# A change to a kernel

A Trainium2 kernel in raw Bass. Each change is traced through the code before it is run; then its result is given, and at the end why.

## The inputs

From the reference program:

~~~python
kernel_name = 'mk_vit_tower_postln_d1_tok_img768_r4_80e2cc'
~~~

The reference program's inputs, by name, type and shape:

~~~text
x: float32 [32, 3, 96, 96]
L0_tok_W: float32 [192, 768]
L0_tok_b: float32 [192]
L0_attn_qv_w: float32 [192, 384]
L0_attn_k_w: float32 [192, 192]
L0_attn_proj_w: float32 [192, 192]
L0_attn_proj_b: float32 [192]
L0_attn_ln_g: float32 [192]
L0_attn_ln_b: float32 [192]
L0_attn_fc1_w: float32 [192, 48]
L0_attn_fc1_b: float32 [48]
L0_attn_fc2_w: float32 [48, 24]
L0_attn_fc2_b: float32 [24]
L0_ffn_ln1_g: float32 [192]
L0_ffn_ln1_b: float32 [192]
L0_ffn_qkv_w: float32 [192, 576]
L0_ffn_qkv_b: float32 [576]
L0_ffn_proj_w: float32 [192, 192]
L0_ffn_proj_b: float32 [192]
L0_ffn_ln2_g: float32 [192]
L0_ffn_ln2_b: float32 [192]
L0_ffn_gate_w: float32 [192, 8]
L0_ffn_w1: float32 [8, 192, 768]
L0_ffn_b1: float32 [8, 768]
L0_ffn_w2: float32 [8, 768, 192]
L0_ffn_b2: float32 [8, 192]
~~~

## The kernel

This version passes the check below. Parts that the changes do not touch are left out, as marked.

~~~python
from contextlib import ExitStack
import concourse.bass as bass
from concourse import mybir
ALU = mybir.AluOpType
ACT = mybir.ActivationFunctionType
F32 = mybir.dt.float32
F16 = mybir.dt.float16
BF16 = mybir.dt.bfloat16
AX_X = mybir.AxisListType.X
B, N, C = 32, 36, 192
NREF = 10
BM = B - NREF
HEADS, HD = 12, 16
JB = 3
T = JB * N
NT = -(-B // JB)
NTOK = NT * T
MT = -(-BM // JB)
KF = 6
HF = C // 2
E1, E2 = C // 4, C // 8
STEPS = 3
EXP, HID = 8, 768
HJ = HID // 128
EPS = 1e-5
SCALE = float(HD) ** -0.5
COS_EPS = 1e-8
FIRST_REF = BM * N - (MT - 1) * T
LAST = B * N - (NT - 1) * T
CHUNKS = [(0, 4), (4, 4), (8, 3)]
P = 128
ET = B * N // P
EC = 3
NC = ET // EC
PASSES = ((0, 0), (0, 1), (1, 0))
PIECES = 3 + 3 * EXP
BAR = 2.0 ** 15
V_TOKB, V_APB, V_ALG, V_ALB, V_FPB = range(5)
G_DIFF, G_LN1, G_LN2 = range(3)
def vit_kernel(nc, d, out):
    with ExitStack() as ctx:
        def sb(name, shape, dt=F32):
            return ctx.enter_context(nc.sbuf_tensor(name, shape, dt))
        def sem(name):
            return ctx.enter_context(nc.semaphore(name))
        bank = [ctx.enter_context(nc.psum_tensor(f"bank{i}", [128, 512], F32)) for i in range(8)]
# ... lines 47 to 62 left out
        wvp = sb("wvph", [HF, 2, 2, C], F16), sb("wvpl", [HF, 2, 2, C], BF16)
        qkbm = sb("qkbm", [128, 2, 3, T])
# ... lines 65 to 69 left out
        ident = sb("ident", [P, P])
# ... lines 71 to 98 left out
        stage = spare[:, 4400:4400 + 2 * HJ * C].rearrange("p (b c) -> p b c", b=2)
        rm = sb("rm", [HF, 2, JB, HF])
        ocT = sb("ocT", [HF, 2, T])
        yb = sb("yb", [T, 2, C])
        stats = sb("stats", [P, 6])
        mv = sb("mv", [P, 4, 2])
        veps = sb("veps", [P, 1])
        nhalf = sb("nhalf", [P, 1])
# ... lines 107 to 109 left out
        h1 = xs
        hb = sb("hb", [T, 2, C])
        x1 = sb("x1", [T, 2, C])
        def at(place, n, rows, dt=F32):
            v = spare[0:rows, place:place + (n if dt == F32 else n // 2)]
            return v if dt == F32 else v.bitcast(dt)
# ... lines 116 to 118 left out
        aoTh = at(5328, 2 * T, HF, F16).rearrange("p (f t) -> p f t", f=2)
        aoTl = at(5436, 2 * T, HF, BF16).rearrange("p (f t) -> p f t", f=2)
        qkT = at(2592, 6 * T, 128).rearrange("p (a g t) -> p a g t", a=2, g=3)
        qkh = at(3240, 6 * T, 128, F16).rearrange("p (a g t) -> p a g t", a=2, g=3)
        qkl = at(3564, 6 * T, 128, BF16).rearrange("p (a g t) -> p a g t", a=2, g=3)
        v2h = at(3888, 2 * HEADS * (HD + 1), T, F16).rearrange("p (b u d) -> p b u d", b=2, u=HEADS)
        v2l = at(4092, 2 * HEADS * (HD + 1), T, BF16).rearrange("p (b u d) -> p b u d", b=2, u=HEADS)
        s_max = sb("s_max", [T, HEADS])
        prob = spare[0:T, 0:HEADS * T].rearrange("p (u m) -> p u m", u=HEADS)
        nmax = sb("nmax", [T, HEADS])
        prec = sb("prec", [T, HEADS])
# ... lines 130 to 132 left out
        base = sb("base", [T, 2, C])
        xn = sb("xn", [T, 2, C])
        xnT = hT
# ... lines 136 to 145 left out
        NH = 4
# ... lines 147 to 150 left out
        res_dram = nc.dram_tensor("res_dram", [NTOK, C], F32, kind="Internal").ap()
        SCR = MT
        scratch = nc.dram_tensor("scratch", [SCR, JB * HEADS * N * HD], F32, kind="Internal").ap()
# ... lines 154 to 157 left out
        ffn_in = sem("ffn_in")
        piece_in = [sem(f"piece_in{b}") for b in range(2)]
        base_stored = [sem(f"base_stored{b}") for b in range(2)]
        o_stored = [sem(f"o_stored{i}") for i in range(2)]
        oc_loaded = [sem(f"oc_loaded{i}") for i in range(4)]
        S = {}
        for name in ("tok_psum h_ready hT_psum hT_ready e1_psum e1_ready ex_psum sq_ready nrm_ready "
                     "exn_ready rb_psum cos_ready th_ready k_psum k_ready g_psum g_ready wqg_psum wqg_ready "
                     "xs_ready hm_ready xT_psum xT_ready qT_psum qv_psum qp_ready vm_ready qTm_ready r_psum rm_ready o_psum "
                     "o_ready ocT_psum ocT_ready y_psum y_read var_ready std_ready pool_chain "
                     "fb_psum fb_ready ones_ready x1_ready h1_ready x1T_psum x1T_ready x1h_ready qk_psum qk_ready v_psum v_ready vl_ready qkh_ready qkl_ready x1l_ready aol_ready vbh_ready "
                     "s_psum nmax_ready p_exp pT_psum pTh_ready pTl_ready ao_psum ao_ready aoT_psum aoT_ready pr_psum "
# ... lines 170 to 174 left out
        NI = STEPS * MT
        def weights(q, low):
            if q < 2:
                return wqk[low][:, q].rearrange("p k c -> p (k c)"), stage[0:HF, q % 2, 0:4 * C]
            if q == 2:
                return wvp[low][:].rearrange("p a k c -> p (a k c)"), stage[0:HF, q % 2, 0:4 * C]
            e, k = (q - 3) // 3, q % 3
            if k < 2:
                return (w1h, w1l)[low][:, e, k, :], stage[0:HF, q % 2, 0:HID]
            return (w2h, w2l)[low][:, e].rearrange("p j c -> p (j c)"), stage[:, q % 2, :]
        EARLY = ["vecs", "fc1", "fc1b", "fc2", "fc2b", "ident", "sel", "rowm", "kw", "wqT", "bdm"]
        DIFF = ["wq", "wqv", "colm", "wpa", "gains"]
        FFN = ["vbb", "qkbm", "gate", "b1", "b2", "iota8"]
# ... lines 188 to 239 left out
        def _(pe):
            def mm(o, l, r, start=True, stop=True):
                return nc.tensor.matmul(o, l, r, start=start, stop=stop)
            def turn(o, i):
                for f in range(2):
                    last = nc.tensor.transpose(o[:, f, :], i[:, f * HF:(f + 1) * HF], ident[0:T, 0:T])
                return last
            def halves(b):
                return bank[b][0:HF, 0:2 * T].rearrange("p (f t) -> p f t", f=2)
            halves2 = bank[0][0:HF, 2 * T:4 * T].rearrange("p (f t) -> p f t", f=2)
            def split_mm(o, left, right):
                n = len(left) * len(PASSES)
                for m, (k, (a, b)) in enumerate((k, ab) for k in range(len(left)) for ab in PASSES):
                    last = mm(o, left[k][a], right[k][b], m == 0, m == n - 1)
                return last
# ... lines 255 to 304 left out
            for i in range(NI + 5):
# ... lines 306 to 332 left out
                if 1 <= i <= NI:
                    pe.wait_ge(S["rm_ready"], q + 1)
                    pe.wait_ge(S["qTm_ready"], q + 1)
                    if q >= 1:
                        pe.wait_ge(S["o_ready"], q)
                    for f in range(2):
                        for j in range(JB):
                            last = mm(bank[5][0:T, f * HF:(f + 1) * HF], qTm[:, q % 2, f, j, :], rm[:, f, j, :], j == 0, j == JB - 1)
                    last.then_inc(S["o_psum"], 1)
                if i >= 5:
                    pe.wait_ge(S["ocT_ready"], p + 1)
                    if p >= 1:
                        pe.wait_ge(S["y_read"], p)
                    for k in range(2):
                        last = mm(bank[7][0:T, 0:C], ocT[:, k, :], wpa[:, k, :], k == 0, k == 1)
                    last.then_inc(S["y_psum"], 1)
            def to_columns(t):
                pe.wait_ge(S["x1_ready"], t + 1)
                turn(halves(0), x1[:, t % 2]).then_inc(S["x1T_psum"], 1)
            pe.wait_ge(ffn_in, 16 * len(FFN))
            pe.wait_ge(S["y_read"], NI)
            pe.wait_ge(S["vbh_ready"], 2)
            pe.wait_ge(S["high_ready"], PIECES)
            pe.wait_ge(S["low_ready"], PIECES)
            split_mm(bank[7][0:T, 0:C], [(vbh[:, k], vbl[:, k]) for k in range(2)],
                     [(wvp[0][:, 1, k], wvp[1][:, 1, k]) for k in range(2)]).then_inc(S["fb_psum"], 1)
            to_columns(0)
            for i in range(NT + 4):
                if i < NT:
                    pe.wait_ge(S["x1h_ready"], i + 1)
                    pe.wait_ge(S["x1l_ready"], i + 1)
                    if i >= 1:
                        pe.wait_ge(S["qk_ready"], 2 * i)
                    x = [(x1Th[:, i % 2, k], x1Tl[:, i % 2, k]) for k in range(2)]
                    for a in range(2):
                        if a == 1 and i >= 4:
                            pe.wait_ge(S["res_ready"], i - 3)
                        for g in range(3):
                            cols = slice(g * 128, (g + 1) * 128)
                            last = split_mm(bank[5 + a][:, g * T:(g + 1) * T], [(wqk[0][:, a, k, cols], wqk[1][:, a, k, cols]) for k in range(2)], x)
                        last.then_inc(S["qk_psum"], 1)
                if i >= 1:
                    pe.wait_ge(S["vl_ready"], min(i, NT))
                if i >= 5:
                    pe.wait_ge(S["xnT_ready"], i - 4)
                if i + 1 < NT:
                    to_columns(i + 1)
                if 0 <= i - 3 < NT:
                    t = i - 3
                    pe.wait_ge(S["ao_ready"], t + 1)
                    turn(halves2, ao[:, t % 2]).then_inc(S["aoT_psum"], 1)
                if 1 <= i <= NT:
                    t = i - 1
                    for r in range(4):
                        pe.wait_ge(S["p_exp"], 4 * t + r + 1)
                        for g in range(3):
                            last = nc.tensor.transpose(bank[1 + r][0:T, g * T:(g + 1) * T], prob[:, 3 * r + g, :], ident[0:T, 0:T])
                        last.then_inc(S["pT_psum"], 1)
                if 0 <= i - 2 < NT:
                    t = i - 2
                    pe.wait_ge(S["pTl_ready"], 4 * (t + 1))
                    pe.wait_ge(S["fb_ready"], 1)
                    if t >= 1:
                        pe.wait_ge(S["ao_ready"], t)
                    for hh in range(HEADS):
                        last = split_mm(bank[7][0:T, hh * (HD + 1):(hh + 1) * (HD + 1)], [(pTh[:, t % 2, hh], pTl[:, t % 2, hh])],
                                        [(v2h[:, t % 2, hh], v2l[:, t % 2, hh])])
                    last.then_inc(S["ao_psum"], 1)
                pe.wait_ge(S["x1T_ready"], min(i + 2, NT))
                if i >= 3:
                    pe.wait_ge(S["aol_ready"], min(i - 2, NT))
                if i < NT:
                    split_mm(bank[0][0:T, 0:C], x, [(wvp[0][:, 0, k], wvp[1][:, 0, k]) for k in range(2)]).then_inc(S["v_psum"], 1)
                if 0 <= i - 4 < NT:
                    t = i - 4
                    pe.wait_ge(S["xn_ready"], t + 1)
                    turn(halves2, xn[:, t % 2]).then_inc(S["xnT_psum"], 1)
                if 0 <= i - 3 < NT:
                    t = i - 3
                    pe.wait_ge(S["aoT_ready"], t + 1)
                    pe.wait_ge(S["aol_ready"], t + 1)
                    pe.wait_ge(S["qk_ready"], 2 * min(i + 1, NT))
                    if t >= 1:
                        pe.wait_ge(S["res_ready"], t)
                    split_mm(bank[6][0:T, 0:C], [(aoTh[:, k], aoTl[:, k]) for k in range(2)],
                             [(wvp[0][:, 1, k], wvp[1][:, 1, k]) for k in range(2)]).then_inc(S["pr_psum"], 1)
                if i < NT:
                    pe.wait_ge(S["qkh_ready"], 2 * (i + 1))
                    pe.wait_ge(S["qkl_ready"], 2 * (i + 1))
# ... lines 422 to 426 left out
                            last = split_mm(bank[1 + r][0:T, g * T:(g + 1) * T], [(qkh[rows, 0, g], qkl[rows, 0, g])],
                                            [(qkh[rows, 1, g], qkl[rows, 1, g])])
                    last.then_inc(S["s_psum"], 1)
            pe.wait_ge(S["xnT_ready"], NT)
            for t in range(ET):
                for k in range(2):
                    last = mm(bank[0][:, t * EXP:(t + 1) * EXP], xnT[:, k, t * P:(t + 1) * P], gate[:, k, :], k == 0, k == 1)
            last.then_inc(S["lg_psum"], 1)
            def first(i):
                e, c = i // NC, i % NC
                cols = slice(c * EC * P, (c + 1) * EC * P)
                for j in range(HJ):
                    m = i * HJ + j
                    if m >= 4:
                        pe.wait_ge(S["hid_ready"], m - 3)
                    for n, (k, (a, b)) in enumerate((k, ab) for k in range(2) for ab in PASSES):
                        last = mm(bank[2 + m % 4][:, 0:EC * P], (w1h, w1l)[a][:, e, k, j * P:(j + 1) * P], (xnh, xnl)[b][:, k, cols],
                                  n == 0, n == 5)
                    last.then_inc(S["hid_psum"], 1)
            def second(i):
                e, c = i // NC, i % NC
                pe.wait_ge(S["hidh_ready"], HJ * (i + 1))
# ... lines 449 to 479 left out
        def _(act):
            def copy(o, i):
                return nc.scalar.activation(o, i, ACT.Copy)
            def halves(b):
                return bank[b][0:HF, 0:2 * T].rearrange("p (f t) -> p f t", f=2)
# ... lines 485 to 502 left out
            def affine(o, i, which):
                for f in range(2):
                    last = nc.scalar.activation(o[:, f], i[:, f], ACT.Identity, scale=gains[:, which, 0, f:f + 1], bias=gains[:, which, 1, f:f + 1])
                return last
            for i in range(PIECES + 3):
# ... lines 508 to 527 left out
                if 5 <= i < NI + 5:
                    q = i - 5
                    act.wait_ge(S["ocT_psum"], q + 1)
                    if q >= 1:
                        act.wait_ge(S["y_psum"], q)
                    copy(ocT[:], halves(6)).then_inc(S["ocT_ready"], 1)
                if 1 <= i <= NI:
                    q = i - 1
                    act.wait_ge(S["o_psum"], q + 1)
                    if q >= 4:
                        act.wait_ge(oc_loaded[q % 4], 16 * (q // 4))
                    copy(osb[:, q % 4], bank[5][0:T, 0:C]).then_inc(S["o_ready"], 1)
                if 3 <= i < PIECES + 3:
                    q = i - 3
                    act.wait_ge(piece_in[q % 2], 16 * (q // 2 + 1))
                    copy(*weights(q, 0)).then_inc(S["high_ready"], 1)
            act.wait_ge(ffn_in, 16 * len(FFN))
            copy(vbh[:], vbb[:]).then_inc(S["vbh_ready"], 1)
            act.wait_ge(S["ones_ready"], 1)
            act.wait_ge(S["low_ready"], PIECES)
            def columns(t):
                act.wait_ge(S["x1T_psum"], t + 1)
                if t >= 1:
                    act.wait_ge(S["x1l_ready"], t)
                affine(x1T, halves(0), G_LN1).then_inc(S["x1T_ready"], 1)
                act.wait_ge(S["x1T_ready"], t + 1)
                if t >= 2:
                    act.wait_ge(S["v_psum"], t - 1)
                copy(x1Th[:, t % 2], x1T).then_inc(S["x1h_ready"], 1)
            columns(0)
            for i in range(NT + 4):
                if 1 <= i <= NT:
                    t = i - 1
                    if t >= 1:
                        act.wait_ge(S["pT_psum"], 4 * t)
                    for r in range(4):
                        act.wait_ge(S["nmax_ready"], 4 * t + r + 1)
                        for g in range(3):
                            hh = 3 * r + g
                            last = nc.scalar.activation(prob[:, hh, :], bank[1 + r][0:T, g * T:(g + 1) * T], ACT.Exp,
                                                        scale=SCALE, bias=nmax[:, hh:hh + 1])
                        last.then_inc(S["p_exp"], 1)
                if 0 <= i - 3 < NT:
                    act.wait_ge(S["aoT_psum"], i - 2)
                if i + 1 < NT:
                    columns(i + 1)
                if 0 <= i - 3 < NT:
                    if i >= 4:
                        act.wait_ge(S["pr_psum"], i - 3)
                    copy(aoTh, halves2).then_inc(S["aoT_ready"], 1)
                if i < NT:
                    for a in range(2):
                        act.wait_ge(S["qk_ready"], 2 * i + a + 1)
                        if i >= 1 and a == 0:
                            act.wait_ge(S["s_psum"], i)
                        copy(qkh[:, a], qkT[:, a]).then_inc(S["qkh_ready"], 1)
                if 1 <= i <= NT:
                    t = i - 1
                    if t >= 2:
                        act.wait_ge(S["ao_psum"], t - 1)
                    for r in range(4):
                        act.wait_ge(S["pT_psum"], 4 * t + r + 1)
                        copy(pTh[:, t % 2, 3 * r:3 * r + 3, :].rearrange("p a b -> p (a b)"), bank[1 + r][0:T, 0:3 * T]).then_inc(S["pTh_ready"], 1)
                if 0 <= i - 4 < NT:
                    t = i - 4
                    act.wait_ge(S["xnT_psum"], t + 1)
                    affine(xnT[:, :, t * T:(t + 1) * T], halves2, G_LN2).then_inc(S["xnT_ready"], 1)
                if i < NT:
                    act.wait_ge(S["v_psum"], i + 1)
                    if i >= 2:
                        act.wait_ge(S["ao_psum"], i - 1)
                    copy(v2h[:, i % 2, :, 0:HD], bank[0][0:T, 0:C].rearrange("p (u d) -> p u d", u=HEADS)).then_inc(S["v_ready"], 1)
            def hidden(i0, i1):
                for i in range(i0, i1):
                    e = i // NC
                    for j in range(HJ):
                        m = i * HJ + j
                        act.wait_ge(S["hid_psum"], m + 1)
                        if m >= NH:
                            act.wait_ge(S["hidl_ready"], m - NH + 1)
                        nc.scalar.activation(hidf[:, m % NH], bank[2 + m % 4][:, 0:EC * P], ACT.Gelu, bias=b1[:, e, j:j + 1]).then_inc(S["hid_ready"], 1)
            act.wait_ge(S["gex_in"], 1)
            nc.scalar.activation(vv[:, 3, :], vv[:, 2, :], ACT.Exp).then_inc(S["gex_ready"], 1)
            hidden(0, 1)
            for c in range(3):
                act.wait_ge(S["gT_psum"], c + 1)
                n = min(4, ET - 4 * c)
                copy(gT[:, 4 * c:4 * c + n, :].rearrange("p a b -> p (a b)"), bank[0][0:EXP, 0:n * P]).then_inc(S["gT_ready"], 1)
            hidden(1, NC * EXP)
        @block.vector
        def _(dve):
            V = nc.vector
# ... lines 620 to 622 left out
            def link(ins):
                chain[0] += 1
                ins.then_inc(S["dve_chain"], 1)
                dve.wait_ge(S["dve_chain"], chain[0])
            def vec(v):
                return vecs[:, v, :]
            def moments(x):
                if n_ln[0]:
                    dve.wait_ge(S["var_ready"], n_ln[0])
                link(V.bn_stats(stats[0:x.shape[0]], x))
                n_ln[0] += 1
                V.bn_aggr(mv[0:x.shape[0], (n_ln[0] - 1) % 4], stats[0:x.shape[0]]).then_inc(S["var_ready"], 1)
                return n_ln[0] - 1
            def centred(o, x, n, r=rstd):
                rows = x.shape[0]
                return V.tensor_scalar(o, x, mv[0:rows, n % 4, 0:1], r[0:rows, n % 4:n % 4 + 1], ALU.subtract, ALU.mult)
            dve.wait_ge(early_in, 16 * len(EARLY))
            for t in range(NT):
                dve.wait_ge(S["tok_psum"], t + 1)
                V.tensor_tensor(h[:, t], bank[t % 2][0:T, 0:C], vec(V_TOKB), ALU.add).then_inc(S["h_ready"], 1)
            dve.wait_ge(S["ex_psum"], 1)
            link(V.tensor_tensor(ex[:], bank[7][0:T, 0:NT * E2].rearrange("p (t e) -> p t e", t=NT),
                                 fc2b[:, None, :].broadcast_to([T, NT, E2]), ALU.add))
            link(V.tensor_tensor(exs[:], ex[:], ex[:], ALU.mult))
            V.tensor_reduce(nrm[:], exs[:], AX_X, ALU.add).then_inc(S["sq_ready"], 1)
            dve.wait_ge(S["g_psum"], 1)
            V.tensor_tensor(gbd[:], bank[2][0:HF, 0:C].rearrange("p (f c) -> p f c", f=2),
# ... lines 650 to 655 left out
            link(V.reciprocal(nrm[:], nrm[:]))
            V.tensor_tensor(ex[:], ex[:], nrm[:, :, None].broadcast_to([T, NT, E2]), ALU.mult).then_inc(S["exn_ready"], 1)
            dve.wait_ge(S["rb_psum"], 1)
            dve.wait_ge(S["exn_ready"], 1)
            link(V.tensor_copy(rb[:], bank[6][0:T, 0:E2]))
            link(V.tensor_tensor(exs[:, 0:MT], ex[:, 0:MT], rb[:, None, :].broadcast_to([T, MT, E2]), ALU.mult))
            V.tensor_reduce(cosm[:], exs[:, 0:MT], AX_X, ALU.add).then_inc(S["cos_ready"], 1)
            dve.wait_ge(S["th_ready"], 1)
            link(V.tensor_scalar(mask[:], th[:], 0.5, 0.5, ALU.mult, ALU.add))
            link(V.tensor_tensor(mask[:, MT - 1:MT], mask[:, MT - 1:MT], rowm[:, 0:1], ALU.mult))
            link(V.tensor_scalar(mask2[:], mask[:], -1.0, 2.0, ALU.mult, ALU.add))
            for t in range(MT):
                V.tensor_scalar(xs[:, t], h[:, t], mask[:, t:t + 1], None, ALU.mult).then_inc(S["xs_ready"], 1)
            for i in range(NI + 6):
                if i < NI:
                    dve.wait_ge(S["qT_psum"], i + 1)
                    if i >= 2:
                        dve.wait_ge(S["o_psum"], i - 1)
                    for f in range(2):
                        last = V.tensor_tensor(qTm[:, i % 2, f], bank[1][0:HF, f * T:(f + 1) * T][:, None, :].broadcast_to([HF, JB, T]), colm[:], ALU.mult)
                    last.then_inc(S["qTm_ready"], 1)
                if 1 <= i <= NI:
                    q = i - 1
                    dve.wait_ge(S["r_psum"], q + 1)
                    if q >= 1:
                        dve.wait_ge(S["o_psum"], q)
                    for f in range(2):
                        last = V.tensor_tensor(rm[:, f], bank[3 + f][0:HF, 0:JB * HF].rearrange("p (j c) -> p j c", j=JB),
                                               bdm[:, 0:1, :].broadcast_to([HF, JB, HF]), ALU.mult)
                    last.then_inc(S["rm_ready"], 1)
                if 5 <= i < NI + 5:
                    q = i - 5
# ... lines 688 to 708 left out
            V.tensor_tensor(fbias[:], bank[7][0:T, 0:C], vec(V_FPB), ALU.add).then_inc(S["fb_ready"], 1)
            dve.wait_ge(ffn_in, 16 * len(FFN))
            first = {}
            def combine(t):
                dve.wait_ge(S["hm_ready"], t + 1)
                if t < MT:
                    link(V.scalar_tensor_tensor(out=xs[:, t], in0=xs[:, t], scalar=mask[:, t:t + 1], in1=h[:, t], op0=ALU.mult, op1=ALU.add))
                first[t] = moments((xs if t < MT else h)[:, t])
            def normalise(t):
                dve.wait_ge(S["std_ready"], first[t] + 1)
                if t >= 2:
                    dve.wait_ge(S["x1T_psum"], t - 1)
                src = (xs if t < MT else h)[:, t]
                centred(x1[:, t % 2], src, first[t], rstd1).then_inc(S["x1_ready"], 1)
                centred(h1[:, t], src, first[t]).then_inc(S["h1_ready"], 1)
            def high(t):
                cols = slice(t * T, (t + 1) * T)
                dve.wait_ge(S["xnT_ready"], t + 1)
                V.tensor_copy(xnh[:, :, cols], xnT[:, :, cols]).then_inc(S["xnh_ready"], 1)
            def columns_low(t):
                dve.wait_ge(S["x1h_ready"], t + 1)
                V.tensor_tensor(x1Tl[:, t % 2], x1T, x1Th[:, t % 2], ALU.subtract).then_inc(S["x1l_ready"], 1)
            combine(0)
            normalise(0)
            columns_low(0)
            combine(1)
            normalise(1)
            combine(2)
            for i in range(NT + 4):
                if 1 <= i <= NT:
                    t = i - 1
                    dve.wait_ge(S["s_psum"], t + 1)
                    for r in range(4):
                        hs = slice(3 * r, 3 * r + 3)
                        link(V.tensor_reduce(s_max[:, hs], bank[1 + r][0:T, 0:3 * T].rearrange("p (u m) -> p u m", u=3), AX_X, ALU.max))
                        V.tensor_scalar(nmax[:, hs], s_max[:, hs], -SCALE, None, ALU.mult).then_inc(S["nmax_ready"], 1)
                if i < NT:
                    for a in range(2):
                        dve.wait_ge(S["qk_psum"], 2 * i + a + 1)
                        if i >= 1 and a == 0:
                            dve.wait_ge(S["qkh_ready"], 2 * i)
                            dve.wait_ge(S["qkl_ready"], 2 * i)
                        V.tensor_tensor(qkT[:, a].rearrange("p g t -> p (g t)"), bank[5 + a][:, 0:3 * T],
                                        qkbm[:, a].rearrange("p g t -> p (g t)"), ALU.add).then_inc(S["qk_ready"], 1)
                if i + 1 < NT:
                    columns_low(i + 1)
                if 0 <= i - 3 < NT:
                    t = i - 3
                    dve.wait_ge(S["aoT_ready"], t + 1)
                    V.tensor_tensor(aoTl, halves2, aoTh, ALU.subtract).then_inc(S["aol_ready"], 1)
                if 1 <= i <= NT:
                    t = i - 1
                    for r in range(4):
                        dve.wait_ge(S["pTh_ready"], 4 * t + r + 1)
                        hs = slice(3 * r, 3 * r + 3)
                        V.tensor_tensor(pTl[:, t % 2, hs].rearrange("p a b -> p (a b)"), bank[1 + r][0:T, 0:3 * T],
                                        pTh[:, t % 2, hs].rearrange("p a b -> p (a b)"), ALU.subtract).then_inc(S["pTl_ready"], 1)
                if 0 <= i - 2 < NT:
                    t = i - 2
                    dve.wait_ge(S["ao_psum"], t + 1)
                    if t >= 2:
                        dve.wait_ge(S["aoT_psum"], t - 1)
                    heads = bank[7][0:T, 0:HEADS * (HD + 1)].rearrange("p (u d) -> p u d", u=HEADS)
                    link(V.reciprocal(prec[:], heads[:, :, HD]))
                    V.tensor_tensor(ao[:, t % 2].rearrange("p (u d) -> p u d", u=HEADS), heads[:, :, 0:HD],
                                    prec[:, :, None].broadcast_to([T, HEADS, HD]), ALU.mult).then_inc(S["ao_ready"], 1)
                if i < NT:
                    dve.wait_ge(S["v_ready"], i + 1)
                    V.tensor_tensor(v2l[:, i % 2, :, 0:HD], bank[0][0:T, 0:C].rearrange("p (u d) -> p u d", u=HEADS),
                                    v2h[:, i % 2, :, 0:HD], ALU.subtract).then_inc(S["vl_ready"], 1)
                second = None
                if 0 <= i - 3 < NT:
                    t = i - 3
                    dve.wait_ge(S["pr_psum"], t + 1)
                    dve.wait_ge(S["hb_ready"], t + 1)
                    V.tensor_tensor(yb[:, t % 2], bank[6][0:T, 0:C], hb[:, t % 2], ALU.add).then_inc(S["res_ready"], 1)
                    dve.wait_ge(S["res_ready"], t + 1)
                    if t >= 2:
                        dve.wait_ge(S["base_ready"], t - 1)
                    second = moments(yb[:, t % 2])
                if i + 2 < NT:
                    normalise(i + 2)
                if i + 3 < NT:
                    combine(i + 3)
                if 0 <= i - 4 < NT:
                    high(i - 4)
                if second is not None:
                    t = i - 3
                    dve.wait_ge(S["std_ready"], second + 1)
                    if t >= 2:
                        dve.wait_ge(S["xnT_psum"], t - 1)
                    centred(xn[:, t % 2], yb[:, t % 2], second).then_inc(S["xn_ready"], 1)
            dve.wait_ge(S["lg_psum"], 1)
            link(V.tensor_copy(lg[:], bank[0][:, 0:ET * EXP].rearrange("p (t e) -> p t e", t=ET)))
            def wide(v):
                return v[:, :, None].broadcast_to([P, ET, EXP])
            def rows8(k):
                return iota8[:, k:k + 1, :].broadcast_to([P, ET, EXP])
# ... lines 807 to 824 left out
            def split(i):
                for j in range(HJ):
                    m = i * HJ + j
                    dve.wait_ge(S["hid_ready"], m + 1)
                    if i >= 2 and j == 0:
                        dve.wait_ge(S["ye_psum"], EC * (i - 1))
                    V.tensor_copy(hidh[:, i % 2, j], hidf[:, m % NH]).then_inc(S["hidh_ready"], 1)
                    dve.wait_ge(S["hidh_ready"], m + 1)
                    V.tensor_tensor(hidl[:, i % 2, j], hidf[:, m % NH], hidh[:, i % 2, j], ALU.subtract).then_inc(S["hidl_ready"], 1)
# ... lines 834 to 861 left out
        def _(pool):
            G = nc.gpsimd
            chain, n_ln = [0], [0]
            def link(ins):
                chain[0] += 1
                ins.then_inc(S["pool_chain"], 1)
                pool.wait_ge(S["pool_chain"], chain[0])
            def root(twice=False, rows=T):
                n = n_ln[0]
                k = slice(n % 4, n % 4 + 1)
                n_ln[0] += 1
                var = mv[0:rows, n % 4, 1:2]
                pool.wait_ge(S["var_ready"], n + 1)
                ve = veps[0:rows]
                link(G.tensor_scalar(ve, var, EPS, None, ALU.add))
                last = G.tensor_tensor(rstd[0:rows, k], ve, nhalf[0:rows], ALU.pow)
                if twice:
                    link(last)
                    link(G.tensor_tensor(ve, var, rstd[0:rows, k], ALU.mult))
                    link(G.tensor_tensor(ve, ve, rstd[0:rows, k], ALU.mult))
                    link(G.tensor_scalar(ve, ve, EPS, None, ALU.add))
                    link(G.tensor_tensor(ve, ve, nhalf[0:rows], ALU.pow))
                    last = G.tensor_tensor(rstd1[:, k], ve, rstd[0:rows, k], ALU.mult)
                last.then_inc(S["std_ready"], 1)
                pool.wait_ge(S["std_ready"], n + 1)
            link(G.memset(nhalf[:], -0.5))
            for i in range(5, PIECES + 3):
                if i < NI + 5:
                    root()
                if i < PIECES + 3:
                    for q in (range(i - 2) if i == 5 else (i - 3,)):
                        o, w = weights(q, 1)
                        pool.wait_ge(S["high_ready"], q + 1)
                        G.tensor_tensor(o, w, weights(q, 0)[0], ALU.subtract).then_inc(S["low_ready"], 1)
            for t in range(3):
                root(twice=True)
            def low(t):
                cols = slice(t * T, (t + 1) * T)
                pool.wait_ge(S["xnh_ready"], t + 1)
                G.tensor_tensor(xnl[:, :, cols], xnT[:, :, cols], xnh[:, :, cols], ALU.subtract).then_inc(S["xnl_ready"], 1)
            for i in range(NT + 4):
                if i < NT:
                    for a in range(2):
                        pool.wait_ge(S["qkh_ready"], 2 * i + a + 1)
                        if i >= 1 and a == 0:
                            pool.wait_ge(S["s_psum"], i)
                        G.tensor_tensor(qkl[:, a], qkT[:, a], qkh[:, a], ALU.subtract).then_inc(S["qkl_ready"], 1)
                if 0 <= i - 2 < NT:
                    t = i - 2
                    pool.wait_ge(S["h1_ready"], t + 1)
                    pool.wait_ge(S["fb_ready"], 1)
                    if t >= 2:
                        pool.wait_ge(S["res_ready"], t - 1)
                    G.tensor_tensor(hb[:, t % 2], h1[:, t], fbias[:], ALU.add).then_inc(S["hb_ready"], 1)
                if 0 <= i - 3 < NT:
                    root()
                    t = i - 3
                    pool.wait_ge(S["res_ready"], t + 1)
                    if t >= 2:
                        pool.wait_ge(base_stored[t % 2], 16 * (t // 2))
                    G.tensor_tensor(base[:, t % 2], yb[:, t % 2], h1[:, t], ALU.add).then_inc(S["base_ready"], 1)
                if i + 3 < NT:
                    root(twice=True)
                if 0 <= i - 4 < NT:
                    low(i - 4)
            for t in range(ET):
                root(rows=P)
def kernel(**inputs):
# ... lines 930 to 933 left out
    def halves(w):
        return w.reshape(2, HF, -1).transpose(1, 0, 2)
# ... lines 936 to 946 left out
    qkbm = np.zeros((2, 3, 4, 32, T), np.float32)
# ... lines 948 to 981 left out
    for name, v in data.items():
        v = np.ascontiguousarray(v, dtype=np.float32)
        arrays["in_" + name] = v
        aps[name] = nc.dram_tensor("in_" + name, v.shape, F32, kind="ExternalInput").ap()
    out = nc.dram_tensor("out", (B, N, C), F32, kind="ExternalOutput").ap()
# ... lines 987 to 990 left out
~~~

## The check

Each version is built for the chip and then run in the instruction-level simulator with its race detector on. The run must end, and the outputs must be finite and agree with the reference within bounds. A version can fail by a data race, a semaphore race, a deadlock, NaN or inf, wrong values, a read of memory that it has not written, or a refusal by the build. The simulator fills memory that was never written with NaN and refuses most reads of bytes that still belong to an earlier tile.

## Change 1, to the kernel above

~~~diff
--- before.py
+++ after.py
@@ -100,7 +100,7 @@
         rm = sb("rm", [HF, 2, JB, HF])
         ocT = sb("ocT", [HF, 2, T])
         yb = sb("yb", [T, 2, C])
-        stats = sb("stats", [P, 6])
+        stats = sb("stats", [P, 2, 6])
         mv = sb("mv", [P, 4, 2])
         veps = sb("veps", [P, 1])
         nhalf = sb("nhalf", [P, 1])
@@ -123,7 +123,6 @@
         qkl = at(3564, 6 * T, 128, BF16).rearrange("p (a g t) -> p a g t", a=2, g=3)
         v2h = at(3888, 2 * HEADS * (HD + 1), T, F16).rearrange("p (b u d) -> p b u d", b=2, u=HEADS)
         v2l = at(4092, 2 * HEADS * (HD + 1), T, BF16).rearrange("p (b u d) -> p b u d", b=2, u=HEADS)
-        s_max = sb("s_max", [T, HEADS])
         prob = spare[0:T, 0:HEADS * T].rearrange("p (u m) -> p u m", u=HEADS)
         nmax = sb("nmax", [T, HEADS])
         prec = sb("prec", [T, HEADS])
@@ -163,7 +162,7 @@
         S = {}
         for name in ("tok_psum h_ready hT_psum hT_ready e1_psum e1_ready ex_psum sq_ready nrm_ready "
                      "exn_ready rb_psum cos_ready th_ready k_psum k_ready g_psum g_ready wqg_psum wqg_ready "
-                     "xs_ready hm_ready xT_psum xT_ready qT_psum qv_psum qp_ready vm_ready qTm_ready r_psum rm_ready o_psum "
+                     "xs_ready hm_ready scaled xT_psum xT_ready qT_psum qv_psum qp_ready vm_ready qTm_ready r_psum rm_ready o_psum "
                      "o_ready ocT_psum ocT_ready y_psum y_read var_ready std_ready pool_chain "
                      "fb_psum fb_ready ones_ready x1_ready h1_ready x1T_psum x1T_ready x1h_ready qk_psum qk_ready v_psum v_ready vl_ready qkh_ready qkl_ready x1l_ready aol_ready vbh_ready "
                      "s_psum nmax_ready p_exp pT_psum pTh_ready pTl_ready ao_psum ao_ready aoT_psum aoT_ready pr_psum "
@@ -346,6 +345,7 @@
                     for k in range(2):
                         last = mm(bank[7][0:T, 0:C], ocT[:, k, :], wpa[:, k, :], k == 0, k == 1)
                     last.then_inc(S["y_psum"], 1)
+            values = bank[7][0:T, HEADS * (HD + 1):HEADS * (HD + 1) + C]
             def to_columns(t):
                 pe.wait_ge(S["x1_ready"], t + 1)
                 turn(halves(0), x1[:, t % 2]).then_inc(S["x1T_psum"], 1)
@@ -365,14 +365,19 @@
                         pe.wait_ge(S["qk_ready"], 2 * i)
                     x = [(x1Th[:, i % 2, k], x1Tl[:, i % 2, k]) for k in range(2)]
                     for a in range(2):
-                        if a == 1 and i >= 4:
-                            pe.wait_ge(S["res_ready"], i - 3)
                         for g in range(3):
                             cols = slice(g * 128, (g + 1) * 128)
                             last = split_mm(bank[5 + a][:, g * T:(g + 1) * T], [(wqk[0][:, a, k, cols], wqk[1][:, a, k, cols]) for k in range(2)], x)
                         last.then_inc(S["qk_psum"], 1)
-                if i >= 1:
-                    pe.wait_ge(S["vl_ready"], min(i, NT))
+                if 1 <= i <= NT:
+                    t = i - 1
+                    for r in range(4):
+                        pe.wait_ge(S["p_exp"], 4 * t + r + 1)
+                        for g in range(3):
+                            last = nc.tensor.transpose(bank[1 + r][0:T, g * T:(g + 1) * T], prob[:, 3 * r + g, :], ident[0:T, 0:T])
+                        last.then_inc(S["pT_psum"], 1)
+                if i >= 4:
+                    pe.wait_ge(S["res_ready"], min(i - 3, NT))
                 if i >= 5:
                     pe.wait_ge(S["xnT_ready"], i - 4)
                 if i + 1 < NT:
@@ -381,41 +386,22 @@
                     t = i - 3
                     pe.wait_ge(S["ao_ready"], t + 1)
                     turn(halves2, ao[:, t % 2]).then_inc(S["aoT_psum"], 1)
-                if 1 <= i <= NT:
-                    t = i - 1
-                    for r in range(4):
-                        pe.wait_ge(S["p_exp"], 4 * t + r + 1)
-                        for g in range(3):
-                            last = nc.tensor.transpose(bank[1 + r][0:T, g * T:(g + 1) * T], prob[:, 3 * r + g, :], ident[0:T, 0:T])
-                        last.then_inc(S["pT_psum"], 1)
                 if 0 <= i - 2 < NT:
                     t = i - 2
                     pe.wait_ge(S["pTl_ready"], 4 * (t + 1))
                     pe.wait_ge(S["fb_ready"], 1)
                     if t >= 1:
                         pe.wait_ge(S["ao_ready"], t)
+                    pe.wait_ge(S["vl_ready"], min(i, NT))
                     for hh in range(HEADS):
                         last = split_mm(bank[7][0:T, hh * (HD + 1):(hh + 1) * (HD + 1)], [(pTh[:, t % 2, hh], pTl[:, t % 2, hh])],
                                         [(v2h[:, t % 2, hh], v2l[:, t % 2, hh])])
                     last.then_inc(S["ao_psum"], 1)
-                pe.wait_ge(S["x1T_ready"], min(i + 2, NT))
-                if i >= 3:
-                    pe.wait_ge(S["aol_ready"], min(i - 2, NT))
                 if i < NT:
-                    split_mm(bank[0][0:T, 0:C], x, [(wvp[0][:, 0, k], wvp[1][:, 0, k]) for k in range(2)]).then_inc(S["v_psum"], 1)
-                if 0 <= i - 4 < NT:
-                    t = i - 4
-                    pe.wait_ge(S["xn_ready"], t + 1)
-                    turn(halves2, xn[:, t % 2]).then_inc(S["xnT_psum"], 1)
-                if 0 <= i - 3 < NT:
-                    t = i - 3
-                    pe.wait_ge(S["aoT_ready"], t + 1)
-                    pe.wait_ge(S["aol_ready"], t + 1)
-                    pe.wait_ge(S["qk_ready"], 2 * min(i + 1, NT))
-                    if t >= 1:
-                        pe.wait_ge(S["res_ready"], t)
-                    split_mm(bank[6][0:T, 0:C], [(aoTh[:, k], aoTl[:, k]) for k in range(2)],
-                             [(wvp[0][:, 1, k], wvp[1][:, 1, k]) for k in range(2)]).then_inc(S["pr_psum"], 1)
+                    pe.wait_ge(S["fb_ready"], 1)
+                    if i >= 1:
+                        pe.wait_ge(S["vl_ready"], i)
+                    split_mm(values, x, [(wvp[0][:, 0, k], wvp[1][:, 0, k]) for k in range(2)]).then_inc(S["v_psum"], 1)
                 if i < NT:
                     pe.wait_ge(S["qkh_ready"], 2 * (i + 1))
                     pe.wait_ge(S["qkl_ready"], 2 * (i + 1))
@@ -427,6 +413,19 @@
                             last = split_mm(bank[1 + r][0:T, g * T:(g + 1) * T], [(qkh[rows, 0, g], qkl[rows, 0, g])],
                                             [(qkh[rows, 1, g], qkl[rows, 1, g])])
                     last.then_inc(S["s_psum"], 1)
+                pe.wait_ge(S["x1T_ready"], min(i + 2, NT))
+                if i >= 3:
+                    pe.wait_ge(S["aol_ready"], min(i - 2, NT))
+                if 0 <= i - 4 < NT:
+                    t = i - 4
+                    pe.wait_ge(S["xn_ready"], t + 1)
+                    turn(halves2, xn[:, t % 2]).then_inc(S["xnT_psum"], 1)
+                if 0 <= i - 3 < NT:
+                    t = i - 3
+                    pe.wait_ge(S["aoT_ready"], t + 1)
+                    pe.wait_ge(S["aol_ready"], t + 1)
+                    split_mm(bank[0][0:T, 0:C], [(aoTh[:, k], aoTl[:, k]) for k in range(2)],
+                             [(wvp[0][:, 1, k], wvp[1][:, 1, k]) for k in range(2)]).then_inc(S["pr_psum"], 1)
             pe.wait_ge(S["xnT_ready"], NT)
             for t in range(ET):
                 for k in range(2):
@@ -540,6 +539,8 @@
                 if 3 <= i < PIECES + 3:
                     q = i - 3
                     act.wait_ge(piece_in[q % 2], 16 * (q // 2 + 1))
+                    if q == 0:
+                        act.wait_ge(S["scaled"], 1)
                     copy(*weights(q, 0)).then_inc(S["high_ready"], 1)
             act.wait_ge(ffn_in, 16 * len(FFN))
             copy(vbh[:], vbb[:]).then_inc(S["vbh_ready"], 1)
@@ -554,8 +555,9 @@
                 if t >= 2:
                     act.wait_ge(S["v_psum"], t - 1)
                 copy(x1Th[:, t % 2], x1T).then_inc(S["x1h_ready"], 1)
+            values = bank[7][0:T, HEADS * (HD + 1):HEADS * (HD + 1) + C]
             columns(0)
-            for i in range(NT + 4):
+            for i in range(NT + 5):
                 if 1 <= i <= NT:
                     t = i - 1
                     if t >= 1:
@@ -565,16 +567,13 @@
                         for g in range(3):
                             hh = 3 * r + g
                             last = nc.scalar.activation(prob[:, hh, :], bank[1 + r][0:T, g * T:(g + 1) * T], ACT.Exp,
-                                                        scale=SCALE, bias=nmax[:, hh:hh + 1])
+                                                        bias=nmax[:, hh:hh + 1])
                         last.then_inc(S["p_exp"], 1)
-                if 0 <= i - 3 < NT:
-                    act.wait_ge(S["aoT_psum"], i - 2)
-                if i + 1 < NT:
-                    columns(i + 1)
-                if 0 <= i - 3 < NT:
-                    if i >= 4:
-                        act.wait_ge(S["pr_psum"], i - 3)
-                    copy(aoTh, halves2).then_inc(S["aoT_ready"], 1)
+                if 0 <= i - 5 < NT:
+                    t = i - 5
+                    act.wait_ge(S["xnT_psum"], t + 1)
+                    act.wait_ge(S["res_ready"], min(t + 2, NT))
+                    affine(xnT[:, :, t * T:(t + 1) * T], halves2, G_LN2).then_inc(S["xnT_ready"], 1)
                 if i < NT:
                     for a in range(2):
                         act.wait_ge(S["qk_ready"], 2 * i + a + 1)
@@ -588,15 +587,18 @@
                     for r in range(4):
                         act.wait_ge(S["pT_psum"], 4 * t + r + 1)
                         copy(pTh[:, t % 2, 3 * r:3 * r + 3, :].rearrange("p a b -> p (a b)"), bank[1 + r][0:T, 0:3 * T]).then_inc(S["pTh_ready"], 1)
-                if 0 <= i - 4 < NT:
-                    t = i - 4
-                    act.wait_ge(S["xnT_psum"], t + 1)
-                    affine(xnT[:, :, t * T:(t + 1) * T], halves2, G_LN2).then_inc(S["xnT_ready"], 1)
+                if 0 <= i - 3 < NT:
+                    act.wait_ge(S["aoT_psum"], i - 2)
+                    if i >= 4:
+                        act.wait_ge(S["pr_psum"], i - 3)
+                    copy(aoTh, halves2).then_inc(S["aoT_ready"], 1)
+                if i + 1 < NT:
+                    columns(i + 1)
                 if i < NT:
                     act.wait_ge(S["v_psum"], i + 1)
                     if i >= 2:
-                        act.wait_ge(S["ao_psum"], i - 1)
-                    copy(v2h[:, i % 2, :, 0:HD], bank[0][0:T, 0:C].rearrange("p (u d) -> p u d", u=HEADS)).then_inc(S["v_ready"], 1)
+                        act.wait_ge(S["ao_ready"], i - 1)
+                    copy(v2h[:, i % 2, :, 0:HD], values.rearrange("p (u d) -> p u d", u=HEADS)).then_inc(S["v_ready"], 1)
             def hidden(i0, i1):
                 for i in range(i0, i1):
                     e = i // NC
@@ -627,11 +629,12 @@
             def vec(v):
                 return vecs[:, v, :]
             def moments(x):
-                if n_ln[0]:
-                    dve.wait_ge(S["var_ready"], n_ln[0])
-                link(V.bn_stats(stats[0:x.shape[0]], x))
+                b = n_ln[0] % 2
+                if n_ln[0] >= 2:
+                    dve.wait_ge(S["var_ready"], n_ln[0] - 1)
+                link(V.bn_stats(stats[0:x.shape[0], b], x))
                 n_ln[0] += 1
-                V.bn_aggr(mv[0:x.shape[0], (n_ln[0] - 1) % 4], stats[0:x.shape[0]]).then_inc(S["var_ready"], 1)
+                V.bn_aggr(mv[0:x.shape[0], (n_ln[0] - 1) % 4], stats[0:x.shape[0], b]).then_inc(S["var_ready"], 1)
                 return n_ln[0] - 1
             def centred(o, x, n, r=rstd):
                 rows = x.shape[0]
@@ -667,6 +670,11 @@
             for t in range(MT):
                 V.tensor_scalar(xs[:, t], h[:, t], mask[:, t:t + 1], None, ALU.mult).then_inc(S["xs_ready"], 1)
             for i in range(NI + 6):
+                if i == 2:
+                    dve.wait_ge(piece_in[0], 16)
+                    dve.wait_ge(ffn_in, 16 * len(FFN))
+                    V.tensor_scalar(stage[0:HF, 0, 0:4 * C], stage[0:HF, 0, 0:4 * C], SCALE, None, ALU.mult).then_inc(S["scaled"], 1)
+                    link(V.tensor_scalar(qkbm[:, 0], qkbm[:, 0], SCALE, None, ALU.mult))
                 if i < NI:
                     dve.wait_ge(S["qT_psum"], i + 1)
                     if i >= 2:
@@ -734,14 +742,21 @@
             combine(1)
             normalise(1)
             combine(2)
-            for i in range(NT + 4):
+            values = bank[7][0:T, HEADS * (HD + 1):HEADS * (HD + 1) + C]
+            for i in range(NT + 5):
                 if 1 <= i <= NT:
                     t = i - 1
                     dve.wait_ge(S["s_psum"], t + 1)
                     for r in range(4):
                         hs = slice(3 * r, 3 * r + 3)
-                        link(V.tensor_reduce(s_max[:, hs], bank[1 + r][0:T, 0:3 * T].rearrange("p (u m) -> p u m", u=3), AX_X, ALU.max))
-                        V.tensor_scalar(nmax[:, hs], s_max[:, hs], -SCALE, None, ALU.mult).then_inc(S["nmax_ready"], 1)
+                        V.tensor_reduce(nmax[:, hs], bank[1 + r][0:T, 0:3 * T].rearrange("p (u m) -> p u m", u=3), AX_X, ALU.max, negate=True).then_inc(S["nmax_ready"], 1)
+                if 0 <= i - 4 < NT:
+                    t = i - 4
+                    dve.wait_ge(S["pr_psum"], t + 1)
+                    dve.wait_ge(S["hb_ready"], t + 1)
+                    if t >= 2:
+                        dve.wait_ge(S["base_ready"], t - 1)
+                    V.tensor_tensor(yb[:, t % 2], bank[0][0:T, 0:C], hb[:, t % 2], ALU.add).then_inc(S["res_ready"], 1)
                 if i < NT:
                     for a in range(2):
                         dve.wait_ge(S["qk_psum"], 2 * i + a + 1)
@@ -750,12 +765,20 @@
                             dve.wait_ge(S["qkl_ready"], 2 * i)
                         V.tensor_tensor(qkT[:, a].rearrange("p g t -> p (g t)"), bank[5 + a][:, 0:3 * T],
                                         qkbm[:, a].rearrange("p g t -> p (g t)"), ALU.add).then_inc(S["qk_ready"], 1)
-                if i + 1 < NT:
-                    columns_low(i + 1)
-                if 0 <= i - 3 < NT:
-                    t = i - 3
-                    dve.wait_ge(S["aoT_ready"], t + 1)
-                    V.tensor_tensor(aoTl, halves2, aoTh, ALU.subtract).then_inc(S["aol_ready"], 1)
+                second = None
+                if 0 <= i - 4 < NT:
+                    t = i - 4
+                    dve.wait_ge(S["res_ready"], t + 1)
+                    second = moments(yb[:, t % 2])
+                if i + 2 < NT:
+                    normalise(i + 2)
+                if i + 3 < NT:
+                    combine(i + 3)
+                if second is not None:
+                    dve.wait_ge(S["std_ready"], second + 1)
+                    if t >= 2:
+                        dve.wait_ge(S["xnT_psum"], t - 1)
+                    centred(xn[:, t % 2], yb[:, t % 2], second).then_inc(S["xn_ready"], 1)
                 if 1 <= i <= NT:
                     t = i - 1
                     for r in range(4):
@@ -772,32 +795,19 @@
                     link(V.reciprocal(prec[:], heads[:, :, HD]))
                     V.tensor_tensor(ao[:, t % 2].rearrange("p (u d) -> p u d", u=HEADS), heads[:, :, 0:HD],
                                     prec[:, :, None].broadcast_to([T, HEADS, HD]), ALU.mult).then_inc(S["ao_ready"], 1)
+                if 0 <= i - 3 < NT:
+                    t = i - 3
+                    dve.wait_ge(S["aoT_ready"], t + 1)
+                    dve.wait_ge(S["x1T_ready"], min(i + 2, NT))
+                    V.tensor_tensor(aoTl, halves2, aoTh, ALU.subtract).then_inc(S["aol_ready"], 1)
+                if i + 1 < NT:
+                    columns_low(i + 1)
                 if i < NT:
                     dve.wait_ge(S["v_ready"], i + 1)
-                    V.tensor_tensor(v2l[:, i % 2, :, 0:HD], bank[0][0:T, 0:C].rearrange("p (u d) -> p u d", u=HEADS),
+                    V.tensor_tensor(v2l[:, i % 2, :, 0:HD], values.rearrange("p (u d) -> p u d", u=HEADS),
                                     v2h[:, i % 2, :, 0:HD], ALU.subtract).then_inc(S["vl_ready"], 1)
-                second = None
-                if 0 <= i - 3 < NT:
-                    t = i - 3
-                    dve.wait_ge(S["pr_psum"], t + 1)
-                    dve.wait_ge(S["hb_ready"], t + 1)
-                    V.tensor_tensor(yb[:, t % 2], bank[6][0:T, 0:C], hb[:, t % 2], ALU.add).then_inc(S["res_ready"], 1)
-                    dve.wait_ge(S["res_ready"], t + 1)
-                    if t >= 2:
-                        dve.wait_ge(S["base_ready"], t - 1)
-                    second = moments(yb[:, t % 2])
-                if i + 2 < NT:
-                    normalise(i + 2)
-                if i + 3 < NT:
-                    combine(i + 3)
-                if 0 <= i - 4 < NT:
-                    high(i - 4)
-                if second is not None:
-                    t = i - 3
-                    dve.wait_ge(S["std_ready"], second + 1)
-                    if t >= 2:
-                        dve.wait_ge(S["xnT_psum"], t - 1)
-                    centred(xn[:, t % 2], yb[:, t % 2], second).then_inc(S["xn_ready"], 1)
+                if 0 <= i - 5 < NT:
+                    high(i - 5)
             dve.wait_ge(S["lg_psum"], 1)
             link(V.tensor_copy(lg[:], bank[0][:, 0:ET * EXP].rearrange("p (t e) -> p t e", t=ET)))
             def wide(v):
@@ -899,31 +909,32 @@
                 cols = slice(t * T, (t + 1) * T)
                 pool.wait_ge(S["xnh_ready"], t + 1)
                 G.tensor_tensor(xnl[:, :, cols], xnT[:, :, cols], xnh[:, :, cols], ALU.subtract).then_inc(S["xnl_ready"], 1)
-            for i in range(NT + 4):
+            for i in range(NT + 5):
+                if 0 <= i - 4 < NT:
+                    root()
                 if i < NT:
                     for a in range(2):
                         pool.wait_ge(S["qkh_ready"], 2 * i + a + 1)
                         if i >= 1 and a == 0:
                             pool.wait_ge(S["s_psum"], i)
                         G.tensor_tensor(qkl[:, a], qkT[:, a], qkh[:, a], ALU.subtract).then_inc(S["qkl_ready"], 1)
-                if 0 <= i - 2 < NT:
-                    t = i - 2
+                if i + 3 < NT:
+                    root(twice=True)
+                if 0 <= i - 4 < NT:
+                    t = i - 4
+                    pool.wait_ge(S["res_ready"], t + 1)
+                    if t >= 2:
+                        pool.wait_ge(base_stored[t % 2], 16 * (t // 2))
+                    G.tensor_tensor(base[:, t % 2], yb[:, t % 2], h1[:, t], ALU.add).then_inc(S["base_ready"], 1)
+                if 0 <= i - 3 < NT:
+                    t = i - 3
                     pool.wait_ge(S["h1_ready"], t + 1)
                     pool.wait_ge(S["fb_ready"], 1)
                     if t >= 2:
                         pool.wait_ge(S["res_ready"], t - 1)
                     G.tensor_tensor(hb[:, t % 2], h1[:, t], fbias[:], ALU.add).then_inc(S["hb_ready"], 1)
-                if 0 <= i - 3 < NT:
-                    root()
-                    t = i - 3
-                    pool.wait_ge(S["res_ready"], t + 1)
-                    if t >= 2:
-                        pool.wait_ge(base_stored[t % 2], 16 * (t // 2))
-                    G.tensor_tensor(base[:, t % 2], yb[:, t % 2], h1[:, t], ALU.add).then_inc(S["base_ready"], 1)
-                if i + 3 < NT:
-                    root(twice=True)
-                if 0 <= i - 4 < NT:
-                    low(i - 4)
+                if 0 <= i - 5 < NT:
+                    low(i - 5)
             for t in range(ET):
                 root(rows=P)
 def kernel(**inputs):
~~~

### Trace

1. Hunks in order.
   - `stats` gains two slots; `s_max` is dropped; semaphore `scaled` is added.
   - PE: `values` names bank 7 columns 204 to 395. The probability transposes move up. The value projection moves from bank 0 to bank 7. The output projection moves from bank 6 to bank 0, after the scores. The `xn` transpose also moves down.
   - ACT: piece 0 waits on `scaled`; Exp loses `scale`; `affine` for `xnT` goes to `i - 5`; `columns` moves later; the `v2h` copy waits on `ao_ready`.
   - DVE: `moments` uses stats slot `n % 2`; at i = 2 it scales stage slot 0 and `qkbm[:, 0]`; the max is one negated reduce; `res` goes to `i - 4`; `values` is read for `v2l`; `high` goes to `i - 5`.
   - Pool: roots, `hb`, `base` and `low` are re-timed to match.

2. Stats: can `bn_stats` n overwrite slot n % 2 while `bn_aggr` n-2 reads it? `dve.wait_ge(S["var_ready"], n_ln[0] - 1)` at n = 2 waits for 1, which is aggr 0. It closes. Mean slot n % 4: combines 0 to 6 take n = 0 to 6. At i = 4, `second` takes 7 (slot 3), whose former user n = 3 was consumed by `normalise(3)` at i = 1. At i = 5, `second` is 9 and the combine is 10. No live slot is overwritten.

3. Scaling: does the factor reach both the weight and the bias, once? Piece 0 gives `wqk[low][:, 0]`, the a = 0 operand, and its bias is `qkbm[:, 0]`. SCALE is 16 to the power -0.5 = 0.25, exact. ACT's high copy waits on `scaled`, and Pool's low subtraction waits on `high_ready`, so both read scaled data. Exp then needs no scale, and the bias is minus the scaled max through `negate=True`. The values agree. DVE waits on `piece_in[0]` and `ffn_in`; where the FFN loads are issued is left out, so that wait is not judged.

4. Deadlock: in PE trip i, `res_ready >= i - 3` needs DVE `res` of tile i-4. That needs `pr_psum` from PE trip i-1 and `hb` from Pool trip i-1. DVE's `s_psum >= i` also comes from PE trip i-1. DVE's `std_ready >= second + 1` needs Pool's leading `root()`, which precedes Pool's `qkl` waits. Pool's order (root, root twice) matches DVE's order (`second`, `combine(i + 3)`). `xnT_ready >= i - 4` needs ACT affine of tile i-5 in ACT trip i, fed by `xnT_psum` from PE trip i-1 and by `res_ready`. With NT = 11, PE ends at i = 14 with the `xn` transpose of tile 10. ACT and DVE end at i = 15 and serve it. No cycle appears.

5. Bank 0 now holds `halves(0)` (columns 0 to 215), `halves2` (216 to 431) and the projection (0 to 191). Do accesses collide? At i = 5 PE waits for `res_ready` 2 and `xnT_ready` 1 before `to_columns(6)`. ACT's `aoTh` copy waits for `aoT_psum`, which follows both transposes. ACT's `columns` follows on the same queue. DVE's `aoTl` waits `x1T_ready >= i + 2`, after ACT's last read. PE's `xn` transpose waits `x1T_ready` and `aol_ready`. The affine reading `halves2` waits `res_ready >= t + 2`, hence after the projection of tile t+1 that PE wrote next and after DVE's read of it. Every same-bank pair has an order, even where columns differ.

6. Banks 1 to 4 with the transposes moved up: transpose r waits `p_exp` 4t+r+1, which follows DVE's reduce of that bank through `nmax_ready`. ACT's copy and then DVE's `pTl` follow in sequence. The new scores come after `pTl_ready` in PE order. For t = 0 at i = 1, what orders `pTl` before scores at i = 1 rests partly on left-out lines just before the score matmuls, so it is not judged.

7. Bank 7 now holds the attention output (columns 0 to 203) and `values` (204 to 395). Trips i = 0 and 1: PE writes only `values`. `fb_ready >= 1` puts DVE's bias read of bank 7 first, and `vl_ready >= i` puts the earlier value readers first. Both close.

8. Trip i = 2. PE waits `pTl_ready` 4, `fb_ready` 1 and `vl_ready` 2, runs the twelve head groups of tile 0 into bank 7, and the last one does `then_inc(S["ao_psum"], 1)`. The next block waits `fb_ready` 1 and `vl_ready` 2, both already met, and runs `split_mm(values, x, ...)` into bank 7. DVE, released by `ao_psum >= 1`, runs `V.reciprocal(prec[:], heads[:, :, HD])` and the multiply over `heads`, reading bank 7, T = 108 rows.
   Question: does any wait of PE hold the value matmuls until `ao_ready` reaches 1? The `ao_ready` waits in PE's trip are the one before `turn(halves2, ao[:, t % 2])` and `pe.wait_ge(S["ao_ready"], t)`, under `t >= 1` and before the head matmuls; at i = 3 each asks for 1, the previous tile. `vl_ready >= i` counts DVE trip i-1, before this read. The operands `x` were waited for at the trip's start. No path runs from DVE's read of tile i-2 to PE's value write.

9. Do disjoint columns save it? The Trainium skill's PSUM page says that two engines in one bank and quadrant at once collide even at disjoint columns, and that the guard must be per bank and quadrant, not per address. Both accesses cover all four quadrants. Overlap in time is likely: PE needs no further wait after the increment, while DVE starts two reads on that same increment.

10. The other bank-7 readers: ACT's `v2h` copy waits `ao_ready >= i - 1`, keeping it off DVE's reading of `heads`. DVE's `v2l` waits `v_ready`. PE's next head matmuls wait `vl_ready >= i`. Those pairs close; the PE write against the `heads` read stays open for i = 2 to 10.

11. Contents of bank 7: would the value groups' first flag spoil the heads? The head groups have finished, and the flag clears bits, not data, so no wrong sums come from it. `v2h` slot i % 2 is rewritten only after `ao_ready` i-1, so tile i-2 has been consumed.

12. Weighing: counts, slots and arithmetic hold. The one open pair is PE's value projection in bank 7 against DVE's `heads` read in bank 7, first at i = 2, unordered on every schedule. The forecast is a data race as a PSUM bank conflict. The remaining doubt is whether the detector judges this pair by bank or by address.

Verdict before the run: it fails with a data race (chance of passing: 25 in 100).

### Result

The version failed with a data race.

~~~text
PsumBankConflict: PSUM bank conflict (core 0): DVE READ(bank7) and the earlier PE WRITE(bank7) both use PSUM bank 7, partitions 0-31, and nothing orders them: the earlier instruction is PE instruction #881 and engine DVE is only synchronized with PE instructions through #875.
Prior Instruction I-1604 :  PE Matmult out=[dt.float32@bank7_set+204:[[512, 108], [1, 192]]] in=[dt.float16@wvph_set+192:[[768, 96], [1, 192]], dt.bfloat16@xT_set+10332:[[14256, 96], [1, 108]]] start_tensor_calc=False stop_tensor_calc=True tile_size=(128, 128) tile_position=(0, 0)  update:S[v_psum]++1
Current Instruction I-7666 : DVE Reciprocal wait:S[ao_psum]>=1 out=[dt.float32@prec_set:[[12, 108], [1, 12]]] in=[dt.float32@bank7_set+16:[[512, 108], [17, 12]]]  update:S[dve_chain]++1
~~~

## Trying a fix

Step 8 found it. PE #881, the `v_psum` matmul at `bank7_set+204`, has nothing ordering it with DVE's Reciprocal at `bank7_set+16`, released by `ao_psum` >= 1. The value block needs `ao_ready` >= i - 1 from i = 2, so DVE has finished both head reads.

~~~diff
--- before.py
+++ after.py
@@ -402,4 +402,6 @@
                     if i >= 1:
                         pe.wait_ge(S["vl_ready"], i)
+                    if i >= 2:
+                        pe.wait_ge(S["ao_ready"], i - 1)
                     split_mm(values, x, [(wvp[0][:, 0, k], wvp[1][:, 0, k]) for k in range(2)]).then_inc(S["v_psum"], 1)
                 if i < NT:
~~~

`ao_ready` rises on DVE's multiply, after the reciprocal, so at i = 2 to 10 both reads precede the value write. The risk is a cycle, but DVE reaches that multiply on `pTl`, `ao_psum` and earlier PE work, none of which needs this trip's `v_psum`. The bank 0 handovers also appear ordered. What remains is a fault behind the first one, in bank 0 or in the left-out lines before the scores. Chance of passing: 87 in 100.

The patched version passed the check.

The run confirms that no access in bank 7 or elsewhere is left unordered for the race detector and that no cycle forms; the patched version was not run on a chip. The wait cures the fault. It gives up the overlap of the value matmuls with DVE's reading and scaling of `heads`, and also holds the scores behind them. The projection stays in bank 7.

## Why change 1 failed

The rule, from the Trainium skill's PSUM page, is that two engines must be kept apart per bank and quadrant, not per address.

Before the change the projection wrote bank 0, so bank 7 held no value matmul in this loop, and DVE could read `heads` while PE projected the values.

A chip is exposed too: the page reports `PSUM_COLLISION` and mostly wrong reader data for such a pair (this kernel was not run there).

The trace in hindsight. The forecast was right. Steps 8 and 9 decided it, and the conflict showed at the first trip that step 8 named. Step 12's doubt, whether the detector judges by bank or by address, is settled: by bank.

Step 6 is not supported by the printed lines in "The new scores come after `pTl_ready` in PE order". The printed wait in PE trip i asks for 4 * (i - 1), which covers tile i-2, while the scores of trip i overwrite the banks that `pTl` of tile i-1 reads. In the failing version their order therefore rests on the left-out lines in every trip from i = 1, not only at i = 1. In the patched version the added `ao_ready` wait also supplies it from i = 2, because DVE's `pTl` of tile i-1 comes before its multiply in the same trip; i = 1 still rests on the left-out lines.

Step 2's numbers count from the first combine. Pool takes NI = 24 roots before that, each waiting on `var_ready`, so n itself is 24 higher; 24 is a multiple of 2 and of 4, so the slots and the conclusion stand.

Step 3 left the issue of the FFN loads unjudged because of left-out lines; the patched version's pass shows that neither that nor the order of the scores stops the simulator.

To carry over. When a matmul's output is moved into free columns of a PSUM bank that another engine reads or writes, look for what orders the new write against each access that another engine makes to the same bank and quadrants, since disjoint columns in one bank and quadrant still conflict.
